# A change to a kernel

A Trainium2 kernel in raw Bass. Each change is traced through the code before it is run; then its result is given, and at the end why.

## The inputs

From the reference program:

~~~python
kernel_name = 'mk_adaln_ffn_d1_seqx_r8_44cdf5'
~~~

The reference program's inputs, by name, type and shape:

~~~text
x: float32 [32, 128, 128]
itok_B_0_15: int32 [32]
L0_cond_fc1_w: float32 [512, 128]
L0_cond_fc1_b: float32 [512]
L0_cond_fc2_w: float32 [96, 512]
L0_cond_fc2_b: float32 [96]
L0_cond_experts_w: float32 [16, 32, 512]
L0_cond_experts_b: float32 [16, 32]
L0_ffn_router_w: float32 [8, 128]
L0_ffn_expert_w1: float32 [8, 512, 128]
L0_ffn_expert_w2: float32 [8, 128, 512]
~~~

## The kernel

This version passes the check below. Parts that the changes do not touch are left out, as marked.

~~~python
from contextlib import ExitStack
from itertools import accumulate
import concourse.bass as bass
from concourse import mybir
F32 = mybir.dt.float32
F32R = mybir.dt.float32r
BF16 = mybir.dt.bfloat16
I32 = mybir.dt.int32
ALU = mybir.AluOpType
ACT = mybir.ActivationFunctionType
AX = mybir.AxisListType.X
P = 128
SEQS = 32
TOKENS = SEQS * P
HID = 512
FB = HID // P
GB = FB // 2
PART = 32
SHARED = P - PART
CEXP = 16
EXP = 8
TOPK = 2
TILE = 512
RPT = TILE // P
CHUNKS = TOKENS // TILE
UNIT = TILE // 2
ROOM = TOKENS // UNIT + 1
MAXU = TOKENS // UNIT
ROW = P + 4
NO_ROW = 1 << 24
FILL_ROW = (EXP * ROOM + 1) * UNIT
FAR = 1 << 20
PIECES = (2, 2) + (4,) * (CHUNKS - 1)
NP = len(PIECES)
LAST = NP - 1
FIRST = (0, *accumulate(PIECES))
LIST_PIECE = (5, 7, LAST)
LIST_WIDE = (3, 4, 9)
NARROW = 7
WIDE = sum(LIST_WIDE)
TILES = WIDE + NARROW
LIST_START = (0, *accumulate(LIST_WIDE))
MAXF = TOKENS // TILE
for _n in (0, 1):
    assert TOPK * FIRST[LIST_PIECE[_n] + 1] * P - EXP * (TILE - 1) > (LIST_START[_n + 1] - 1) * TILE
assert (TOPK * TOKENS + EXP * (UNIT - 1)) // UNIT <= 2 * WIDE + NARROW and NARROW == EXP - 1
XB, YB, WB, PB, RB = 3, 4, 3, 3, 3
def blocks(t):
    return RPT if t < WIDE else RPT // 2
def scattered(t):
    return sum(blocks(i) for i in range(t % 2, t + 1, 2))
def loads_of_cexp(p):
    return sum(PIECES[p % 2:p + 1:2])
def wait(eng, sem, value):
    if value > 0:
        eng.wait_ge(sem, value)
def build(nc, xT, x, itok, fc1T, fc1_b, fc2T, fc2_b, cexpT, cexp_b, routerT, w1T, w2T, out):
    slots = nc.dram_tensor("slots", (FILL_ROW + TILE, ROW), F32, kind="Internal").ap()
    results = nc.dram_tensor("results", (TOPK * TOKENS, P), F32, kind="Internal").ap()
    with ExitStack() as ctx:
        def sb(name, shape, dt=F32):
            return ctx.enter_context(nc.sbuf_tensor(name, shape, dt))
        def ps(name, shape):
            return ctx.enter_context(nc.psum_tensor(name, shape, F32))
        def sem(name):
            return ctx.enter_context(nc.semaphore(name))
        def at(name, shape, offset, dt=F32):
            return nc.alloc_sbuf_tensor_at(name, shape, dt, offset=offset)
        def aligned():
            return (nc.sbuf_base + 31) // 32 * 32
        base = aligned()
        sb("stage", [P, 3 * TOKENS])
        ends = tuple(base + 4 * n for n in accumulate(
            (2 * RPT * 4 * FB * PART, YB * TOPK * RPT * ROW, 2 * HID, 2 * RPT * P)))
        assert ends[-1] <= base + 12 * TOKENS
        cond = at("cond", [P, 2, RPT, 4, FB, PART], base)
        y_rows = at("y_rows", [P, YB, TOPK, RPT, ROW], ends[0])
        fc1 = at("fc1", [P, 2, HID], ends[1], F32R)
# ... lines 79 to 96 left out
        hs_raw = at("hs_raw", [P, 2, 2, GB, GB * TILE], base)
        yT = sb("yT", [P, TILE])
        rows = sb("rows", [P, RB, RPT, P])
        picked = sb("picked", [P, PB, RPT, ROW])
        filler = sb("filler", [P, RPT, ROW])
        ident = sb("ident", [P, P])
        router = sb("router", [P, EXP])
        fc1_bias = sb("fc1_bias", [P, FB])
        bias = sb("bias", [P, P])
        hot = sb("hot", [P, SEQS])
        ones_b = sb("ones_b", [P, P], BF16)
        before = sb("before", [P, P], BF16)
# ... lines 109 to 127 left out
        itok_f = sb("itok_f", [P, SEQS])
        top = sb("top", [P, RPT, EXP])
        top_exp = sb("top_exp", [P, RPT, EXP], mybir.dt.uint32)
        gap = sb("gap", [P, 2, RPT])
        chosen = sb("chosen", [P, RPT, TOPK, EXP], BF16)
# ... lines 133 to 141 left out
        over = sb("over", [P, EXP, MAXU])
        full_of = sb("full_of", [P, EXP])
        upto = sb("upto", [P, EXP])
        below = sb("below", [P, EXP])
        left = sb("left", [P, EXP])
        taken = [sb(f"taken{n}", [P, EXP]) for n in range(3)]
        origin = sb("origin", [P, EXP])
        jump = sb("jump", [P, EXP])
        passed = sb("passed", [P, MAXU, EXP])
        skipped = sb("skipped", [P, MAXU, EXP])
        where_f = sb("where_f", [P, MAXU])
        where_t = sb("where_t", [P, MAXU])
        owner_f = sb("owner_f", [P, MAXU])
        units = sb("units", [P, EXP])
        odd = sb("odd", [P, EXP])
        odds = sb("odds", [P, 1])
        where_i = sb("where_i", [P, TILES], I32)
        owner_i = sb("owner_i", [P, TILES], I32)
        end_i = sb("end_i", [P, EXP], I32)
        back_row = sb("back_row", [P, TILES, RPT], I32)
        back_gate = sb("back_gate", [P, TILES, RPT])
        hp = ps("hp", [P, GB, GB * TILE])
        dd = ps("dd", [P, 2, RPT, P])
        tr = ps("tr", [P, RPT, P])
        misc = ps("misc", [P, TILE])
        dn, dx = (dd[:, n, :, :].rearrange("p r d -> p (r d)") for n in range(2))
        def scored(r):
            return tr[:, 0, r * EXP:(r + 1) * EXP]
        def ranked(r0, r1):
            return misc[:, 0:EXP * (RPT + 1)].rearrange("p (e r) -> p e r", r=RPT + 1)[:, :, r0:r1]
        def turned(r):
            return tr[:, r, :] if r < RPT // 2 else misc[:, r * P:(r + 1) * P]
        s_const, s_ones, s_filler, s_bias0, s_itok0 =\
            (sem(n) for n in ("s_const", "s_ones", "s_filler", "s_bias0", "s_itok0"))
        s_itok, s_itoks, s_fc1, s_fc1b, s_fc2, s_router, s_biasin =\
            (sem(n) for n in ("s_itok", "s_itoks", "s_fc1", "s_fc1b", "s_fc2", "s_router", "s_biasin"))
        s_x = [sem(f"s_x{n}") for n in range(XB)]
        s_cexp = [sem(f"s_cexp{n}") for n in range(2)]
        s_fc1hi, s_fc1lo, s_fc2all = (sem(n) for n in ("s_fc1hi", "s_fc1lo", "s_fc2all"))
        s_raw = [sem(f"s_raw{n}") for n in range(EXP)]
        s_whi, s_wlo = (sem(n) for n in ("s_whi", "s_wlo"))
        a_xhi, a_xlo, a_up, a_gelu, a_bias, a_down =\
            (sem(n) for n in ("a_xhi", "a_xlo", "a_up", "a_gelu", "a_bias", "a_down"))
        a_y, a_turn, a_yT, a_score, a_copy, a_gap, a_gate, a_either, a_rank, a_slot =\
            (sem(n) for n in ("a_y", "a_turn", "a_yT", "a_score", "a_copy", "a_gap", "a_gate", "a_either", "a_rank",
                              "a_slot"))
        s_chain = sem("s_chain")
        s_go = sem("s_go")
        s_spread = [sem(f"s_spread{n}") for n in range(NP)]
        s_list, s_end, s_fillout = (sem(n) for n in ("s_list", "s_end", "s_fillout"))
        s_pick = [sem(f"s_pick{n}") for n in range(PB)]
        s_w1 = [sem(f"s_w1{n}") for n in range(WB)]
        s_w2 = [sem(f"s_w2{n}") for n in range(WB)]
        c_in, c_xhi, c_xlo, c_up, c_gelu, c_hi, c_lo, c_down, c_flat, c_turn, c_rows_act, c_rows_dve =\
# ... lines 196 to 203 left out
        def raw_of(e):
            return ffn_raw[:, e, :, 1, :]
        def by_token(rows3):
            return rows3.rearrange("s p d -> (s p d)").rearrange("(c p n) -> p c n", p=P, n=TILE)
        def by_block(group, width):
            return group.rearrange("p (n t) -> p n t", t=TILE)[:, :, 0:width]
        block_ctx = ctx.enter_context(nc.Block())
        @block_ctx.sync
        def _(sp):
            def load_x(p):
                wait(sp, a_up, FB * (p - XB + 1))
                sp.dma_start(xs_raw[:, p % XB, 1, 0:PIECES[p] * P], xT[:, FIRST[p] * P:FIRST[p + 1] * P])\
                  .then_inc(s_x[p % XB], 16)
            def load_cexp(p):
                wait(sp, a_down, p - 1)
                for r in range(PIECES[p]):
                    e = sp.value_load(itok_row[0:1, FIRST[p] + r:FIRST[p] + r + 1], min_val=0, max_val=CEXP - 1)
                    sp.dma_start(cond[:, p % 2, r, 3, :, :].rearrange("p f c -> p (f c)"),
                                 cexpT[bass.ds(e, 1), :, :].rearrange("e p n -> p (e n)"))\
                      .then_inc(s_cexp[p % 2], 16)
            def load_expert(e):
                for n, w in enumerate((w1T, w2T)):
                    sp.dma_start(raw_of(e)[:, n, :], w[:, e, :]).then_inc(s_raw[e], 16)
# ... lines 227 to 246 left out
            def write_filler(e):
                n = RPT if e == EXP - 1 else RPT // 2
                row = sp.value_load(end_i[0:1, e:e + 1], min_val=e * ROOM * UNIT, max_val=e * ROOM * UNIT + TOKENS)
                sp.dma_start(slots[bass.ds(row, n * P), :].rearrange("(p r) w -> p (r w)", p=P),
                             filler[:, 0:n, :].rearrange("p r w -> p (r w)")).then_inc(s_fillout, 16)
            def landed(p0, p1):
                for p in range(p0, p1):
                    sp.wait_ge(s_spread[p], 16 * TOPK * PIECES[p])
            def pick(t):
                row = sp.value_load(where_i[0:1, t:t + 1], min_val=0, max_val=FILL_ROW)
                wait(sp, c_xlo, t - PB + 1)
                sp.dma_start(picked[:, t % PB, 0:blocks(t), :].rearrange("p r w -> p (r w)"),
                             slots[bass.ds(row, blocks(t) * P), :].rearrange("(p r) w -> p (r w)", p=P))\
                  .then_inc(s_pick[t % PB], 16)
            def load_raw(dst, w, n, e, sems):
                sp.dma_start(dst[:, n, 0, :], w[:, bass.ds(e, 1), :].rearrange("p e n -> p (e n)"))\
                  .then_inc(sems[n], 16)
            def load_weights(dst, which, n, e, sems):
                sp.dma_start(dst[:, n, :, :].rearrange("p h n -> p (h n)").bitcast(F32),
                             ffn[:, bass.ds(e, 1), which, :, :].rearrange("p e h n -> p (e h n)").bitcast(F32))\
                  .then_inc(sems[n], 16)
            def load_w1(t):
                wait(sp, c_up, 2 * (t - WB + 1))
                if t < WIDE:
                    load_weights(w1, 0, t % WB, owners[t], s_w1)
                else:
                    load_raw(w1_raw, w1T, t % WB, owners[t], s_w1)
            def load_w2(t):
                wait(sp, c_down, t - WB + 1)
                if t < WIDE:
                    load_weights(w2, 1, t % WB, owners[t], s_w2)
                else:
                    load_raw(w2_raw, w2T, t % WB, owners[t], s_w2)
            owners = []
            for t in range(TILES):
# ... lines 282 to 285 left out
                for n in range(3):
                    if t == LIST_START[n]:
                        sp.wait_ge(s_list, n + 1)
                        landed(LIST_PIECE[n - 1] + 1 if n else 0, LIST_PIECE[n] + 1)
                        sp.sem_inc(s_go, 1)
                owners.append(sp.value_load(owner_i[0:1, t:t + 1], min_val=0, max_val=EXP - 1))
# ... lines 292 to 294 left out
                load_w1(t)
                if t and t not in LIST_START[1:3]:
                    load_w2(t - 1)
                if t == 4:
# ... lines 299 to 303 left out
                if t == LIST_START[2]:
                    sp.wait_ge(a_up, FB * NP)
                    sp.wait_ge(a_down, NP)
                    sp.wait_ge(a_copy, NP)
# ... lines 308 to 318 left out
        def _(pool):
# ... lines 320 to 349 left out
            shared = cond[:, 0, 0, 0:3, :, :].rearrange("p g f c -> p (g f c)").unsqueeze(1)\
                .to_broadcast((P, 2, FB * SHARED))
            for n, r in ((1, 0), (0, 2), (1, 2)):
                pool.tensor_copy(cond[:, n, r:r + 2, 0:3, :, :].rearrange("p r g f c -> p r (g f c)"), shared)\
                    .then_inc(s_fc2all, 1)
            for p in range(NP):
                pool.wait_ge(a_copy, p + 1)
                pool.wait_ge(a_gate, TOPK * (p + 1))
                pool.wait_ge(a_slot, p + 1)
                for r in range(PIECES[p]):
                    for k in range(TOPK):
                        n = r * TOPK + k
# ... lines 362 to 364 left out
            for t in range(TILES):
                pool.wait_ge(c_rows_act, t + 1)
                pool.wait_ge(c_rows_dve, min(t + 1, WIDE))
                for r in range(blocks(t)):
                    if t and r == blocks(t) // 2:
                        pool.wait_ge(s_zout[(t - 1) % 2], 16 * scattered(t - 1))
                        pool.sem_inc(s_done, 1)
# ... lines 372 to 378 left out
        def _(act):
# ... lines 380 to 385 left out
            act.dma_start(bias[CEXP:CEXP + 1, 0:SHARED], fc2_b).then_inc(s_biasin, 16)
            act.dma_start(router[:, :], routerT).then_inc(s_router, 16)
            act.wait_ge(s_ones, 1)
            act.activation(warm[:, :], ones_f[:, 0:1], ACT.Gelu)
            def fc1_high(g):
                cols = slice(g * GB * P, (g + 1) * GB * P)
                act.activation(fc1[:, 0, cols], fc1_raw[:, cols], ACT.Copy).then_inc(s_fc1hi, 1)
            def x_high(p):
                act.wait_ge(s_x[p % XB], 16 * (p // XB + 1))
                cols = slice(0, PIECES[p] * P)
                act.activation(xs[:, p % XB, 0, cols], xs_raw[:, p % XB, 1, cols], ACT.Copy)\
                   .then_inc(a_xhi, 1)
            def gelu(p, f):
                act.wait_ge(a_up, FB * p + f + 1)
                wait(act, a_down, p - 1)
                g, n = f // GB, f % GB
                cols = slice(n * TILE, n * TILE + PIECES[p] * P)
                act.activation(hs_raw[:, p % 2, 1, g, cols], hp[:, g, cols], ACT.Gelu,
                               bias=fc1_bias[:, f:f + 1]).then_inc(a_gelu, 1)
            def y_first(p):
                act.wait_ge(a_down, p + 1)
                if p >= YB:
                    act.wait_ge(s_spread[p - YB], 16 * TOPK * PIECES[p - YB])
                n = PIECES[p]
                act.activation(y_rows[:, p % YB, 0, 0:n, 0:P], dd[:, p % 2, 0:n, :], ACT.Copy).then_inc(a_y, 1)
            def y_turned(p):
                act.wait_ge(a_turn, p + 1)
                wait(act, a_score, p)
                n = PIECES[p]
                act.activation(yT[:, 0:n * P], tr[:, 0:n, :].rearrange("p r d -> p (r d)"), ACT.Copy).then_inc(a_yT, 1)
            def lean(p):
                act.wait_ge(a_gap, p + 1)
                n = PIECES[p]
                for k in range(TOPK):
                    act.activation(y_rows[:, p % YB, k, 0:n, P + 1:P + 2].rearrange("p r w -> p (r w)"),
                                   gap[:, p % 2, 0:n], ACT.Tanh, scale=0.5 - k).then_inc(a_gate, 1)
            def expert_high(e):
                act.wait_ge(s_raw[e], 32)
                act.activation(ffn[:, e, :, 0, :], raw_of(e), ACT.Copy).then_inc(s_whi, 1)
            def picked_high(t):
                act.wait_ge(c_in, t + 1)
                wait(act, c_up, 2 * (t - XB + 1))
                width = blocks(t) * P
                to = xs[:, (NP + t) % XB, 0, 0:width] if t < WIDE else xs_raw[:, (NP + t) % XB, 0, 0:width]
                act.activation(to, dx[:, 0:width], ACT.Copy).then_inc(c_xhi, 1)
            def tile_gelu(t, g):
                act.wait_ge(c_up, 2 * t + g + 1)
                wait(act, c_down, t - 1)
                width = blocks(t) * P
                act.activation(by_block(hs_raw[:, (NP + t) % 2, 1, g, :], width),
                               by_block(hp[:, g, :], width), ACT.Gelu).then_inc(c_gelu, 1)
            def tile_high(t, g):
                act.wait_ge(c_gelu, 2 * t + g + 1)
                width = blocks(t) * P
                act.activation(by_block(hs[:, (NP + t) % 2, 0, g, :], width),
                               by_block(hs_raw[:, (NP + t) % 2, 1, g, :], width), ACT.Copy)\
                   .then_inc(c_hi, 1)
            def rows_act(t):
                act.wait_ge(c_turn, t + 1)
                wait(act, s_done, t - RB + 1)
                for r in range(RPT // 2):
                    ins = act.activation(rows[:, t % RB, r, :], turned(r), ACT.Copy, scale=back_gate[:, t, r:r + 1])
                ins.then_inc(c_rows_act, 1)
            act.wait_ge(s_fc1, 16)
            fc1_high(0)
            x_high(0)
            fc1_high(1)
            act.wait_ge(s_fc1b, 16)
            for p in range(NP):
                for f in range(FB):
                    gelu(p, f)
                if p:
                    y_turned(p - 1)
                if p + 1 < NP:
                    x_high(p + 1)
                else:
                    picked_high(0)
                if 1 <= p <= EXP:
                    expert_high(p - 1)
                if p:
                    lean(p - 1)
                y_first(p)
            tile_gelu(0, 0)
            y_turned(LAST)
            tile_high(0, 0)
            picked_high(1)
            tile_gelu(0, 1)
            tile_high(0, 1)
            tile_gelu(1, 0)
            lean(LAST)
            picked_high(2)
            tile_high(1, 0)
            tile_gelu(1, 1)
            tile_high(1, 1)
            for t in range(2, TILES):
                tile_gelu(t, 0)
                if t + 1 < TILES:
                    picked_high(t + 1)
                if t < WIDE:
                    tile_high(t, 0)
                rows_act(t - 2)
                tile_gelu(t, 1)
                if t < WIDE:
                    tile_high(t, 1)
            rows_act(TILES - 2)
            rows_act(TILES - 1)
        @block_ctx.vector
        def _(dve):
            links = [0]
            def link(ins):
                links[0] += 1
                ins.then_inc(s_chain, 1)
                dve.wait_ge(s_chain, links[0])
            def fc1_low(g):
                dve.wait_ge(s_fc1hi, g + 1)
                cols = slice(g * GB * P, (g + 1) * GB * P)
                dve.tensor_tensor(fc1[:, 1, cols], fc1_raw[:, cols], fc1[:, 0, cols].bitcast(F32),
                                  ALU.subtract).then_inc(s_fc1lo, 1)
            def x_low(p):
                dve.wait_ge(a_xhi, p + 1)
                cols = slice(0, PIECES[p] * P)
                dve.tensor_tensor(xs[:, p % XB, 1, cols], xs_raw[:, p % XB, 1, cols],
                                  xs[:, p % XB, 0, cols].bitcast(F32), ALU.subtract).then_inc(a_xlo, 1)
            def bias_of(p):
                wait(dve, a_down, p - 1)
                n = PIECES[p]
                dve.tensor_tensor(own_bias[:, p % 2, 0:n, :],
                                  hot[:, FIRST[p]:FIRST[p + 1]].unsqueeze(2).to_broadcast((P, n, P)),
                                  bias[:, :].unsqueeze(1).to_broadcast((P, n, P)), ALU.mult).then_inc(a_bias, 1)
            def y_second(p):
                dve.wait_ge(a_y, p + 1)
                b, n = p % YB, PIECES[p]
                c, r0 = FIRST[p] // RPT, FIRST[p] % RPT
                dve.tensor_copy(y_rows[:, b, :, 0:n, P:P + 1].bitcast(I32).rearrange("p k r w -> p k (r w)"),
                                result_row[:, c, :, r0:r0 + n])
                dve.tensor_copy(y_rows[:, b, 1, 0:n, 0:P], y_rows[:, b, 0, 0:n, 0:P]).then_inc(a_copy, 1)
            def flat_of(per_expert):
                return per_expert[:, :, :].rearrange("p e r -> p (e r)")
            def choose(p):
                dve.wait_ge(a_score, p + 1)
                n = PIECES[p]
                for r in range(n):
                    ins = dve.max(top[:, r, :], scored(r))
                link(ins)
                for r in range(n):
                    ins = dve.max_index(top_exp[:, r, :], top[:, r, :], scored(r))
                link(ins)
            def mark(p):
                n = PIECES[p]
                wait(dve, a_gate, TOPK * (p - 1))
                dve.tensor_tensor(gap[:, p % 2, 0:n], top[:, 0:n, 0], top[:, 0:n, 1], ALU.subtract).then_inc(a_gap, 1)
                link(dve.tensor_tensor(
                    chosen[:, 0:n, :, :], exp_f[:, :].unsqueeze(1).unsqueeze(1).to_broadcast((P, n, TOPK, EXP)),
                    top_exp[:, 0:n, 0:TOPK].unsqueeze(3).to_broadcast((P, n, TOPK, EXP)), ALU.is_equal))
                wait(dve, a_rank, p)
                link(dve.tensor_tensor(either[:, :, 0:n], chosen[:, 0:n, 0, :].rearrange("p r e -> p e r"),
                                       chosen[:, 0:n, 1, :].rearrange("p r e -> p e r"), ALU.add))
                dve.tensor_tensor_scan(flat_of(ahead)[:, 1:], flat_of(again)[:, :-1], flat_of(either)[:, :-1], 0.0,
                                       ALU.mult, ALU.add).then_inc(a_either, 1)
            def place_pairs(p):
                dve.wait_ge(a_rank, p + 1)
                n = PIECES[p]
                link(dve.tensor_tensor(place[:, 0:n, :], ranked(0, n).rearrange("p e r -> p r e"),
                                       run[:, p, :].unsqueeze(1).to_broadcast((P, n, EXP)), ALU.add))
                link(dve.tensor_tensor(place_c[:, 0:n, :, :],
                                       place[:, 0:n, :].unsqueeze(2).to_broadcast((P, n, TOPK, EXP)),
                                       chosen[:, 0:n, :, :], ALU.mult))
                dve.tensor_tensor(run[:, p + 1, :], ranked(n, n + 1).rearrange("p e r -> p (e r)"), run[:, p, :], ALU.add)
                link(dve.tensor_reduce(slot_f[:, 0:n * TOPK], place_c[:, 0:n, :, :].rearrange("p r k e -> p (r k) e"),
                                       AX, ALU.add))
                dve.tensor_copy(slot[:, p, 0:n * TOPK], slot_f[:, 0:n * TOPK]).then_inc(a_slot, 1)
            def list_tiles(cols, counts, per):
# ... lines 558 to 569 left out
            def take(n, have, got):
                link(dve.tensor_tensor_scan(upto[:, :], ones_f[:, :], have, 0.0, ALU.mult, ALU.add))
                link(dve.tensor_tensor(below[:, :], upto[:, :], have, ALU.subtract))
                link(dve.tensor_scalar(left[:, :], below[:, :], -1.0, float(n), ALU.mult, ALU.add))
                link(dve.scalar_tensor_tensor(got, left[:, :], 0.0, have, ALU.max, ALU.min))
                link(dve.scalar_tensor_tensor(origin[:, :], below[:, :], -float(TILE), room[:, :], ALU.mult, ALU.add))
            def early_counts(i):
                link(dve.tensor_tensor(count[:, :], run[:, LIST_PIECE[i] + 1, :], room[:, :], ALU.subtract))
                link(dve.tensor_tensor(over[:, :, 0:MAXF], count[:, :].unsqueeze(2).to_broadcast((P, EXP, MAXF)),
                                       full[:, :].unsqueeze(1).to_broadcast((P, EXP, MAXF)), ALU.is_ge))
                link(dve.tensor_reduce(full_of[:, :], over[:, :, 0:MAXF], AX, ALU.add))
                if i:
                    link(dve.tensor_tensor(full_of[:, :], full_of[:, :], taken[0][:, :], ALU.subtract))
                take(LIST_WIDE[i], full_of[:, :], taken[2 * i][:, :])
            def early_list(i):
                if i:
                    link(dve.scalar_tensor_tensor(origin[:, :], taken[0][:, :], float(TILE), origin[:, :],
                                                  ALU.mult, ALU.add))
                    link(dve.tensor_tensor(taken[1][:, :], taken[0][:, :], taken[2][:, :], ALU.add))
                list_tiles(slice(LIST_START[i], LIST_START[i + 1]), upto[:, :], 0)
                dve.sem_inc(s_list, 1)
# ... lines 591 to 608 left out
            def narrow_list():
                link(dve.scalar_tensor_tensor(odd[:, :], taken[2][:, :], -2.0, units[:, :], ALU.mult, ALU.add))
                link(dve.tensor_tensor_scan(upto[:, :], ones_f[:, :], odd[:, :], 0.0, ALU.mult, ALU.add))
                link(dve.tensor_tensor(below[:, :], upto[:, :], odd[:, :], ALU.subtract))
                link(dve.scalar_tensor_tensor(origin[:, :], below[:, :], -float(UNIT), room[:, :], ALU.mult, ALU.add))
                link(dve.tensor_tensor(left[:, :], taken[1][:, :], taken[2][:, :], ALU.add))
                link(dve.scalar_tensor_tensor(origin[:, :], left[:, :], float(TILE), origin[:, :], ALU.mult, ALU.add))
                list_tiles(slice(WIDE, TILES), upto[:, :], 1)
                dve.sem_inc(s_list, 1)
            def expert_low(e):
                dve.wait_ge(s_whi, e + 1)
                dve.tensor_tensor(ffn[:, e, :, 1, :], raw_of(e), ffn[:, e, :, 0, :].bitcast(F32), ALU.subtract)\
                   .then_inc(s_wlo, 1)
            def picked_low(t):
                dve.wait_ge(c_xhi if t < WIDE else c_in, t + 1)
                n, width = blocks(t), blocks(t) * P
                dve.tensor_copy(back_row[:, t, 0:n], picked[:, t % PB, 0:n, P:P + 1].bitcast(I32)
                                .rearrange("p r w -> p (r w)"))
                ins = dve.tensor_scalar(back_gate[:, t, 0:n], picked[:, t % PB, 0:n, P + 1:P + 2]
                                        .rearrange("p r w -> p (r w)"), 0.5, 0.5, ALU.mult, ALU.add)
                if t < WIDE:
                    ins = dve.tensor_tensor(xs[:, (NP + t) % XB, 1, 0:width], dx[:, 0:width],
                                            xs[:, (NP + t) % XB, 0, 0:width].bitcast(F32), ALU.subtract)
                ins.then_inc(c_xlo, 1)
            def tile_low(t, g):
                dve.wait_ge(c_hi, 2 * t + g + 1)
                width = blocks(t) * P
                u = (NP + t) % 2
                dve.tensor_tensor(by_block(hs[:, u, 1, g, :], width), by_block(hs_raw[:, u, 1, g, :], width),
                                  by_block(hs[:, u, 0, g, :], width).bitcast(F32), ALU.subtract).then_inc(c_lo, 1)
            def flat(t):
                dve.wait_ge(c_down, t + 1)
                wait(dve, c_turn, t)
                width = blocks(t) * P
                dve.tensor_copy(yT[:, 0:width], dn[:, 0:width]).then_inc(c_flat, 1)
            def rows_dve(t):
                dve.wait_ge(c_turn, t + 1)
                wait(dve, s_done, t - RB + 1)
                for r in range(RPT // 2, RPT):
                    ins = dve.tensor_scalar(rows[:, t % RB, r, :], turned(r), back_gate[:, t, r:r + 1], None, ALU.mult)
                ins.then_inc(c_rows_dve, 1)
            fc1_low(0)
            x_low(0)
            fc1_low(1)
            dve.wait_ge(s_const, 16)
            dve.tensor_copy(part_f[:, :], part_i[:, :])
            dve.wait_ge(s_itoks, 16)
            link(dve.tensor_copy(itok_f[:, :], itok_all[:, :]))
            link(dve.tensor_scalar(hot[:, :], itok_f[:, :], part_f[:, 0:1], None, ALU.is_equal))
            dve.wait_ge(s_biasin, 32)
            bias_of(0)
            dve.tensor_copy(exp_f[:, :], exp_i[:, :])
            dve.tensor_copy(room[:, :], room_i[:, :])
            dve.tensor_copy(run[:, 0, :], room_i[:, :])
            dve.tensor_copy(fill[:, :], fill_i[:, :])
            dve.tensor_copy(full[:, :], full_i[:, :])
            dve.tensor_copy(tile_f[:, :], tile_i[:, :])
            dve.tensor_copy(step_f[:, :, :], step_i[:, :, :])
            dve.memset(jump[:, EXP - 1:EXP], float(FAR))
            for p in range(NP):
                if p >= 2:
                    place_pairs(p - 2)
                    if p - 2 == LIST_PIECE[0]:
                        early_counts(0)
                        early_list(0)
                if p:
                    y_second(p - 1)
                if p + 1 < NP:
                    bias_of(p + 1)
                if 2 <= p <= EXP:
                    expert_low(p - 2)
                if p + 1 < NP:
                    x_low(p + 1)
                else:
                    picked_low(0)
                if p:
                    choose(p - 1)
                    mark(p - 1)
            expert_low(EXP - 1)
            place_pairs(LAST - 1)
            early_counts(1)
            y_second(LAST)
            tile_low(0, 0)
            picked_low(1)
            choose(LAST)
            mark(LAST)
            tile_low(0, 1)
            early_list(1)
            place_pairs(LAST)
            dve.tensor_copy(end_i[:, :], run[:, NP, :]).then_inc(s_end, 1)
            picked_low(2)
            tile_low(1, 0)
            flat(0)
            tile_low(1, 1)
            for t in range(2, TILES):
                if t + 1 < TILES:
                    picked_low(t + 1)
                if t - 2 < WIDE:
                    rows_dve(t - 2)
                if t < WIDE:
                    tile_low(t, 0)
                flat(t - 1)
                if t < WIDE:
                    tile_low(t, 1)
                if t == 2:
                    last_list()
                if t == 3:
                    narrow_list()
            flat(TILES - 1)
            dve.wait_ge(s_xrows, 16)
            for c in range(CHUNKS):
                dve.wait_ge(s_z[c], 16)
                dve.tensor_tensor(z[:, c, 0, :], z[:, c, 0, :], z[:, c, 1, :], ALU.add).then_inc(s_sum, 1)
                dve.wait_ge(s_sum, c + 1)
                dve.tensor_tensor(z[:, c, 0, :], z[:, c, 0, :], x_rows[:, c, :], ALU.add)\
                   .then_inc(s_fin, 1)
        @block_ctx.tensor
        def _(pe):
            PASSES = ((0, 1), (1, 0), (0, 0))
            def up(p):
                pe.wait_ge(a_xlo, p + 1)
                width = PIECES[p] * P
                for f in range(FB):
                    g, n = f // GB, f % GB
                    if p == 0 and n == 0:
                        pe.wait_ge(s_fc1lo, g + 1)
                    for m, (w, v) in enumerate(PASSES):
                        mm = pe.matmul(hp[:, g, n * TILE:n * TILE + width], fc1[:, w, f * P:(f + 1) * P],
                                       xs[:, p % XB, v, 0:width], start=m == 0, stop=m == 2)
                    mm.then_inc(a_up, 1)
            def down_bias(p):
                pe.wait_ge(a_bias, p + 1)
                wait(pe, a_y, p - 1)
                n = PIECES[p]
                pe.matmul(dd[:, p % 2, 0:n, :].rearrange("p r d -> p (r d)"), ones_f[:, 0:1].to_broadcast((P, P)),
                          own_bias[:, p % 2, 0:n, :].rearrange("p r d -> p (r d)"), start=True, stop=False)
            def down(p, r0, r1):
                if r0 == 0:
                    pe.wait_ge(a_gelu, FB * (p + 1))
                    pe.wait_ge(s_cexp[p % 2], 16 * loads_of_cexp(p))
                for r in range(r0, r1):
                    for f in range(FB):
                        g, n = f // GB, f % GB
                        mm = pe.matmul(dd[:, p % 2, r, :], hs_raw[:, p % 2, 1, g, n * TILE + r * P:n * TILE + (r + 1) * P],
                                       cond[:, p % 2, r, :, f, :], start=False,
                                       stop=r == PIECES[p] - 1 and f == FB - 1)
                if r1 == PIECES[p]:
                    mm.then_inc(a_down, 1)
            def turn_y(p):
                pe.wait_ge(a_y, p + 1)
                for r in range(PIECES[p]):
                    mm = pe.transpose(tr[:, r, :], y_rows[:, p % YB, 0, r, 0:P], ident[:, :])
                mm.then_inc(a_turn, 1)
            def score(p):
                pe.wait_ge(a_yT, p + 1)
                for r in range(PIECES[p]):
                    mm = pe.matmul(scored(r), yT[:, r * P:(r + 1) * P], router[:, :], start=True, stop=True)
                mm.then_inc(a_score, 1)
            def rank(p):
                pe.wait_ge(a_either, p + 1)
                wait(pe, a_slot, p)
                n = PIECES[p]
                pe.matmul(ranked(0, n + 1), before[:, :], either[:, :, 0:n + 1], start=True, stop=False)
                pe.matmul(ranked(0, n + 1), ones_b[:, :], ahead[:, :, 0:n + 1], start=False, stop=True)\
                  .then_inc(a_rank, 1)
            def keep_clock(n):
                wide = ones_b[:, :].unsqueeze(1).to_broadcast((P, TILE // P, P))
                with pe.Fori(0, n):
                    pe.matmul(hp[:, 0, 0:TILE], ones_b[:, :], wide, start=True, stop=True)
            def turn_in(t):
                pe.wait_ge(s_pick[t % PB], 16 * (t // PB + 1))
                if t == 0:
                    pe.wait_ge(a_y, NP - 1)
                wait(pe, c_xlo, t)
                if t > WIDE:
                    pe.wait_ge(c_xhi, t)
                for r in range(blocks(t)):
                    mm = pe.transpose(dx[:, r * P:(r + 1) * P], picked[:, t % PB, r, 0:P], ident[:, :])
                mm.then_inc(c_in, 1)
            def tile_up(t, g):
                if g == 0:
                    pe.wait_ge(c_xlo if t < WIDE else c_xhi, t + 1)
                    pe.wait_ge(s_w1[t % WB], 16 * (t // WB + 1))
                wait(pe, c_gelu, 2 * (t - 1) + g + 1)
                width, x = blocks(t) * P, (NP + t) % XB
                for n in range(GB):
                    f = g * GB + n
                    to, cols = hp[:, g, n * TILE:n * TILE + width], slice(f * P, (f + 1) * P)
                    if t < WIDE:
                        for m, (w, v) in enumerate(PASSES):
                            mm = pe.matmul(to, w1[:, t % WB, w, cols], xs[:, x, v, 0:width], start=m == 0, stop=m == 2)
                    else:
                        mm = pe.matmul(to, w1_raw[:, t % WB, 0, cols], xs_raw[:, x, 0, 0:width], start=True, stop=True)
                mm.then_inc(c_up, 1)
            def tile_down(t, g):
                pe.wait_ge(c_lo if t < WIDE else c_gelu, 2 * t + g + 1)
                if g == 0:
                    pe.wait_ge(s_w2[t % WB], 16 * (t // WB + 1))
                    wait(pe, c_flat, t)
                width, h = blocks(t) * P, (NP + t) % 2
                for n in range(GB):
                    f = g * GB + n
                    cols, rows_of = slice(f * P, (f + 1) * P), slice(n * TILE, n * TILE + width)
                    first, last = f == 0, f == FB - 1
                    if t < WIDE:
                        for m, (w, v) in enumerate(PASSES):
                            mm = pe.matmul(dn[:, 0:width], w2[:, t % WB, w, cols], hs[:, h, v, g, rows_of],
                                           start=first and m == 0, stop=last and m == 2)
                    else:
                        mm = pe.matmul(dn[:, 0:width], w2_raw[:, t % WB, 0, cols], hs_raw[:, h, 1, g, rows_of],
                                       start=first, stop=last)
                if g == 1:
                    mm.then_inc(c_down, 1)
            def turn_out(t):
                pe.wait_ge(c_flat, t + 1)
                wait(pe, c_rows_act, t)
                wait(pe, c_rows_dve, min(t, WIDE))
                for r in range(blocks(t)):
                    mm = pe.transpose(turned(r), yT[:, r * P:(r + 1) * P], ident[:, :])
                mm.then_inc(c_turn, 1)
            pe.wait_ge(s_ones, 2)
            keep_clock(14)
            for p in range(NP):
                up(p)
                if p == 1:
                    pe.wait_ge(s_const, 18)
                if p:
                    turn_y(p - 1)
                down_bias(p)
                if p == 0:
                    pe.wait_ge(s_fc2, 32)
                elif p < 4:
                    pe.wait_ge(s_fc2all, (0, 1, 2, 3)[p])
                if p == LAST:
                    turn_in(0)
                down(p, 0, 1)
                if p:
                    if p == 1:
                        pe.wait_ge(s_router, 16)
                    score(p - 1)
                down(p, 1, PIECES[p])
                if p:
                    rank(p - 1)
            tile_up(0, 0)
            turn_y(LAST)
            turn_in(1)
            tile_up(0, 1)
            score(LAST)
            tile_up(1, 0)
            turn_in(2)
            tile_down(0, 0)
            rank(LAST)
            tile_up(1, 1)
            tile_down(0, 1)
            pe.wait_ge(a_slot, NP)
            for t in range(2, TILES):
                tile_up(t, 0)
                if t + 1 < TILES:
                    turn_in(t + 1)
                turn_out(t - 2)
                tile_down(t - 1, 0)
                tile_up(t, 1)
                tile_down(t - 1, 1)
            turn_out(TILES - 2)
            tile_down(TILES - 1, 0)
            tile_down(TILES - 1, 1)
            turn_out(TILES - 1)
def kernel(x, itok_B_0_15, L0_cond_fc1_w, L0_cond_fc1_b, L0_cond_fc2_w, L0_cond_fc2_b,
           L0_cond_experts_w, L0_cond_experts_b, L0_ffn_router_w, L0_ffn_expert_w1, L0_ffn_expert_w2):
    import numpy as np
    import concourse.bacc as bacc
    from concourse.bass_utils import run_bass_kernel_spmd
    x = np.ascontiguousarray(x)
    arrays = {
# ... lines 883 to 885 left out
        "fc1T": np.asarray(L0_cond_fc1_w).T,
        "fc1_b": np.asarray(L0_cond_fc1_b).reshape(FB, P).T,
        "fc2T": np.asarray(L0_cond_fc2_w).reshape(SHARED // PART, PART, FB, P).transpose(3, 0, 2, 1)
                  .reshape(P, SHARED * FB),
        "fc2_b": np.asarray(L0_cond_fc2_b).reshape(1, SHARED),
        "cexpT": np.asarray(L0_cond_experts_w).reshape(CEXP, PART, FB, P).transpose(0, 3, 2, 1)
                   .reshape(CEXP, P, FB * PART),
        "cexp_b": np.asarray(L0_cond_experts_b),
        "routerT": np.asarray(L0_ffn_router_w).T,
        "w1T": np.asarray(L0_ffn_expert_w1).transpose(2, 0, 1),
        "w2T": np.asarray(L0_ffn_expert_w2).reshape(EXP, P, FB, P).transpose(3, 0, 2, 1).reshape(P, EXP, HID),
    }
    arrays = {"in_" + k: np.ascontiguousarray(v) for k, v in arrays.items()}
    nc = bacc.Bacc("TRN2", target_bir_lowering=False, num_devices=1)
    args = [nc.dram_tensor(k, v.shape, mybir.dt.from_np(v.dtype), kind="ExternalInput").ap()
            for k, v in arrays.items()]
    out = nc.dram_tensor("out", (SEQS, P, P), F32, kind="ExternalOutput").ap()
    build(nc, *args, out)
    r = run_bass_kernel_spmd(nc, [arrays], core_ids=[0])
    return r.results[0]["out"]
~~~

## The check

Each version is built for the chip and then run in the instruction-level simulator with its race detector on. The run must end, and the outputs must be finite and agree with the reference within bounds. A version can fail by a data race, a semaphore race, a deadlock, NaN or inf, wrong values, a read of memory that it has not written, or a refusal by the build. The simulator fills memory that was never written with NaN and refuses most reads of bytes that still belong to an earlier tile.

## Change 1, to the kernel above

~~~diff
--- before.py
+++ after.py
@@ -45,6 +45,7 @@
     assert TOPK * FIRST[LIST_PIECE[_n] + 1] * P - EXP * (TILE - 1) > (LIST_START[_n + 1] - 1) * TILE
 assert (TOPK * TOKENS + EXP * (UNIT - 1)) // UNIT <= 2 * WIDE + NARROW and NARROW == EXP - 1
 XB, YB, WB, PB, RB = 3, 4, 3, 3, 3
+SOON = 4
 def blocks(t):
     return RPT if t < WIDE else RPT // 2
 def scattered(t):
@@ -165,8 +166,9 @@
         tr = ps("tr", [P, RPT, P])
         misc = ps("misc", [P, TILE])
         dn, dx = (dd[:, n, :, :].rearrange("p r d -> p (r d)") for n in range(2))
-        def scored(r):
-            return tr[:, 0, r * EXP:(r + 1) * EXP]
+        def scored(p, r):
+            c = EXP * (RPT + 1) + (p % 2 * RPT + r) * EXP
+            return misc[:, c:c + EXP]
         def ranked(r0, r1):
             return misc[:, 0:EXP * (RPT + 1)].rearrange("p (e r) -> p e r", r=RPT + 1)[:, :, r0:r1]
         def turned(r):
@@ -451,24 +453,28 @@
             x_high(0)
             fc1_high(1)
             act.wait_ge(s_fc1b, 16)
-            for p in range(NP):
-                for f in range(FB):
-                    gelu(p, f)
-                if p:
-                    y_turned(p - 1)
+            for p in range(NP + 1):
+                if p < NP:
+                    for f in range(FB):
+                        gelu(p, f)
+                if p - 3 >= SOON:
+                    lean(p - 3)
+                if p >= 2:
+                    y_turned(p - 2)
                 if p + 1 < NP:
                     x_high(p + 1)
-                else:
-                    picked_high(0)
                 if 1 <= p <= EXP:
                     expert_high(p - 1)
+                if 0 <= p - 2 < SOON:
+                    lean(p - 2)
                 if p:
-                    lean(p - 1)
-                y_first(p)
+                    y_first(p - 1)
+            picked_high(0)
             tile_gelu(0, 0)
             y_turned(LAST)
             tile_high(0, 0)
             picked_high(1)
+            lean(LAST - 1)
             tile_gelu(0, 1)
             tile_high(0, 1)
             tile_gelu(1, 0)
@@ -525,10 +531,10 @@
                 dve.wait_ge(a_score, p + 1)
                 n = PIECES[p]
                 for r in range(n):
-                    ins = dve.max(top[:, r, :], scored(r))
+                    ins = dve.max(top[:, r, :], scored(p, r))
                 link(ins)
                 for r in range(n):
-                    ins = dve.max_index(top_exp[:, r, :], top[:, r, :], scored(r))
+                    ins = dve.max_index(top_exp[:, r, :], top[:, r, :], scored(p, r))
                 link(ins)
             def mark(p):
                 n = PIECES[p]
@@ -665,29 +671,36 @@
             dve.tensor_copy(tile_f[:, :], tile_i[:, :])
             dve.tensor_copy(step_f[:, :, :], step_i[:, :, :])
             dve.memset(jump[:, EXP - 1:EXP], float(FAR))
-            for p in range(NP):
+            for p in range(NP + 1):
+                if 0 <= p - 3 < SOON:
+                    place_pairs(p - 3)
                 if p >= 2:
-                    place_pairs(p - 2)
-                    if p - 2 == LIST_PIECE[0]:
-                        early_counts(0)
-                        early_list(0)
-                if p:
-                    y_second(p - 1)
+                    y_second(p - 2)
+                if p - 3 >= SOON:
+                    choose(p - 3)
+                    mark(p - 3)
                 if p + 1 < NP:
                     bias_of(p + 1)
-                if 2 <= p <= EXP:
+                if 1 <= p - 1 < EXP:
                     expert_low(p - 2)
                 if p + 1 < NP:
                     x_low(p + 1)
-                else:
-                    picked_low(0)
-                if p:
-                    choose(p - 1)
-                    mark(p - 1)
-            expert_low(EXP - 1)
+                if 0 <= p - 2 < SOON:
+                    choose(p - 2)
+                    mark(p - 2)
+                if p - 3 >= SOON:
+                    place_pairs(p - 3)
+                    if p - 3 == LIST_PIECE[0]:
+                        early_counts(0)
+                        early_list(0)
+                if p == LAST:
+                    expert_low(EXP - 1)
+            y_second(LAST)
+            picked_low(0)
+            choose(LAST - 1)
+            mark(LAST - 1)
             place_pairs(LAST - 1)
             early_counts(1)
-            y_second(LAST)
             tile_low(0, 0)
             picked_low(1)
             choose(LAST)
@@ -732,6 +745,8 @@
                     g, n = f // GB, f % GB
                     if p == 0 and n == 0:
                         pe.wait_ge(s_fc1lo, g + 1)
+                    if p:
+                        pe.wait_ge(a_gelu, FB * (p - 1) + f + 1)
                     for m, (w, v) in enumerate(PASSES):
                         mm = pe.matmul(hp[:, g, n * TILE:n * TILE + width], fc1[:, w, f * P:(f + 1) * P],
                                        xs[:, p % XB, v, 0:width], start=m == 0, stop=m == 2)
@@ -762,7 +777,7 @@
             def score(p):
                 pe.wait_ge(a_yT, p + 1)
                 for r in range(PIECES[p]):
-                    mm = pe.matmul(scored(r), yT[:, r * P:(r + 1) * P], router[:, :], start=True, stop=True)
+                    mm = pe.matmul(scored(p, r), yT[:, r * P:(r + 1) * P], router[:, :], start=True, stop=True)
                 mm.then_inc(a_score, 1)
             def rank(p):
                 pe.wait_ge(a_either, p + 1)
@@ -828,29 +843,37 @@
                 mm.then_inc(c_turn, 1)
             pe.wait_ge(s_ones, 2)
             keep_clock(14)
-            for p in range(NP):
-                up(p)
+            for p in range(NP + 1):
+                if p < NP:
+                    up(p)
+                if p == 0:
+                    continue
                 if p == 1:
                     pe.wait_ge(s_const, 18)
-                if p:
-                    turn_y(p - 1)
-                down_bias(p)
-                if p == 0:
                     pe.wait_ge(s_fc2, 32)
-                elif p < 4:
-                    pe.wait_ge(s_fc2all, (0, 1, 2, 3)[p])
-                if p == LAST:
-                    turn_in(0)
-                down(p, 0, 1)
-                if p:
-                    if p == 1:
+                elif p <= 4:
+                    pe.wait_ge(s_fc2all, p - 1)
+                if p >= 2:
+                    turn_y(p - 2)
+                down_bias(p - 1)
+                if p >= 2 and p - 2 < SOON:
+                    down(p - 1, 0, 1)
+                    if p == 2:
                         pe.wait_ge(s_router, 16)
-                    score(p - 1)
-                down(p, 1, PIECES[p])
-                if p:
-                    rank(p - 1)
+                    score(p - 2)
+                    down(p - 1, 1, PIECES[p - 1])
+                    rank(p - 2)
+                else:
+                    down(p - 1, 0, PIECES[p - 1] // 2)
+                    if p - 3 >= SOON:
+                        rank(p - 3)
+                    down(p - 1, PIECES[p - 1] // 2, PIECES[p - 1])
+                    if p >= 2:
+                        score(p - 2)
+            turn_in(0)
             tile_up(0, 0)
             turn_y(LAST)
+            rank(LAST - 1)
             turn_in(1)
             tile_up(0, 1)
             score(LAST)
~~~

### Trace

1. The hunks, in order.
   - `SOON = 4` is new.
   - `scored(p, r)` moves from `tr` to `misc`, columns 40 + (p%2*4+r)*8.
   - ACT loop: NP+1 trips. `y_turned(p-2)`, `lean(p-2)` and `y_first(p-1)` each shift a trip later, and `lean(p-3)` two trips. `picked_high(0)` follows the loop, and `lean(LAST-1)` comes after `picked_high(1)`.
   - `choose` uses the new `scored`.
   - DVE loop: NP+1 trips, with `place_pairs(p-3)`, `y_second(p-2)`, and `choose`/`mark` of p-2 or p-3. The tail is reordered.
   - `up` gains a wait on `a_gelu`.
   - `score` writes the new columns.
   - PE loop: `up(p)` precedes `down(p-1)`. `score(p-2)` is followed by `rank(p-2)` early on, and later by `rank(p-3)` one trip on. `turn_in(0)` and `rank(LAST-1)` move to the tail.

2. Constants. CHUNKS = 8, so NP = 9, LAST = 8, PIECES = (2,2,4,4,4,4,4,4,4), and LIST_PIECE = (5,7,8). The score columns end before 40 + 7*8 + 8 = 104 of 512. `ranked` uses columns 0..39, and `turned(2..3)` uses 256..511. No bytes overlap between scores and ranks. All of `misc` is one 2 KiB bank.

3. Does `up(p)` overwrite `hp` before Gelu reads it? It now precedes `down(p-1)`, which used to carry the `a_gelu` wait. The new line `pe.wait_ge(a_gelu, FB * (p - 1) + f + 1)` covers each f in turn: for p=1, f=0 it needs 1, which is gelu(0,0). Each (g,n) is its own bank, so this is ordered.

4. `dd` banks. `down_bias(p-1)` still has `wait(pe, a_y, p - 1)` in its own index, so dd[:, p%2] has been read. `turn_in(0)` writes `dx` = dd[1], last used by piece 7. It waits for `a_y` 8, which is y_first(7). `dn` = dd[0] is first written by `tile_down(0, 0)`, after `turn_y(LAST)` has waited for `a_y` 9. Closed.

5. `tr` and `yT`. `turn_y(p)` follows `score(p-1)` on PE, and that score waited for `a_yT` p, so `tr` has been read. `y_turned` waits for `a_score` p before it rewrites `yT`. Closed.

6. Does the new order deadlock?
   - Trip 2: PE score(0) needs y_turned(0) at ACT trip 2. That needs turn_y(0), which needs y_first(0) at ACT trip 1. That needs down(0) at PE trip 1. `rank(0)` needs mark(0) at DVE trip 2.
   - Trip 7: ACT `lean(4)` needs mark(4) at DVE trip 7, after score(4) of PE trip 6. PE `rank(4)` needs `a_either` 5 from the same mark, and `a_slot` 4 from place_pairs(3) at DVE trip 6. DVE `bias_of(8)` waits for `a_down` 7, which follows rank(4), but mark(4) stands before it.
   - Trip 9: y_first(8) needs s_spread[4], hence place_pairs(4) at DVE trip 7 and lean(4) at ACT trip 7.
   - Tail: rank(7) needs mark(7), after picked_low(0), which needs picked_high(0), after turn_in(0). `mark(7)` waits for `a_gate` 12, reached by lean(5). `mark(8)` waits for 14, reached by lean(6). No cycle shows in the printed lines. The sync loader's placement of loads is left out.

7. DVE scratch. Trip 6 has place_pairs(3) and no mark. Trip 7 runs choose(4), mark(4), place_pairs(4), so `chosen` is not overwritten early. `gap[p%2]` is held by the `a_gate` wait. expert_low runs 0..6 on trips 2..8 and 7 at p == 8, after expert_high(7) of ACT trip 8. early_counts(0) follows place_pairs(5), and early_counts(1) follows place_pairs(7). Counts agree.

8. Score slots by bytes. score(p) reuses the columns of p-2. Before score(6) at PE trip 8, `rank(5)` waited for `a_either` 6, so choose(4) is over. Before score(5), rank(4) waited for choose(4). Byte reuse is safe. Each `start=True` of a score clears bits over the bank, but the two matmuls of `rank` are adjacent on PE, so no group is broken.

9. Is the bank itself safe? The Trainium skill's PSUM page says a TensorE write and a VectorE read in one bank and quadrant at the same time raise PSUM_COLLISION even on disjoint columns, and that guarding goes by bank. The DVE readers of `misc` are `choose` (scores) and `place_pairs` (`ranked(0, n)` and `ranked(n, n + 1)`). PE writers are score and rank.
   - rank(p) waits for `a_slot` p and `a_either` p+1, so it is ordered after both kinds of earlier reads.
   - score(p) waits only for `a_yT` p+1. Does that imply place_pairs(p-1)? Take p=1. PE trip 3 order is up(3) (x_low(3), DVE trip 2), turn_y(1) (y_first(1)), down_bias(2) (bias_of(2), DVE trip 1), down(2,0,1), score(1). ACT before y_turned(1) waits for mark(0) through lean(0). place_pairs(0) is first in DVE trip 3 and raises only `a_slot`, which nothing ahead of score(1) awaits on PE or ACT.

10. A later case, p=5. PE trip 7 runs down(6,0,2), rank(4), down(6,2,4), score(5). DVE trip 7 runs mark(4), bias_of(8), x_low(8), place_pairs(4). bias_of(8) waits for `a_down` 7, the end of down(6,2,4), directly before score(5). x_low(8) waits for x_high(8), which ACT issues right after y_turned(5). So place_pairs(4) reads `ranked` from `misc` near the moment score(5) writes `misc`, and neither waits for the other. PE's next wait on `a_slot` 5 is in rank(5), after score(5). In the tail, score(8) against place_pairs(7) is open as well: tile_up(0,1) and turn_in(1) wait for no `a_slot`.

11. Was this bank guarded before? Scores lived in `tr`, and only rank wrote `misc` in the loop, with `wait(pe, a_slot, p)`. The line `pe.wait_ge(a_slot, NP)` ahead of the tile loop guards columns 256..511 from readers of columns 0..39, which only makes sense bank-wise. The change breaks that discipline.

12. Weighing. Waits, byte reuse and counts hold in the printed lines. The open fault is the score write against the `place_pairs` read in the one bank of `misc`, present from piece 1 on. Byte ranges are disjoint, so a detector working purely by bytes would let it through and values would be right. The forecast is a PSUM bank conflict reported as a race.

Verdict before the run: it fails with a data race (chance of passing: 30 in 100).

### Result

The version failed with a data race.

~~~text
PsumBankConflict: PSUM bank conflict (core 0): PE WRITE(misc) and the earlier DVE READ(misc) both use PSUM bank 7, partitions 0-31, and nothing orders them: the earlier instruction is DVE instruction #35 and engine PE is only synchronized with DVE instructions through #32.
Prior Instruction I-2788 : DVE TensorTensor wait:S[s_chain]>=8 out=[dt.float32@run_set+8:[[80, 128], [1, 8]]] in=[dt.float32@misc_set+2:[[512, 128], [5, 8]], dt.float32@run_set:[[80, 128], [1, 8]]] op=AluOpType.add 
Current Instruction I-3648 :  PE Matmult wait:S[a_yT]>=2 out=[dt.float32@misc_set+72:[[512, 128], [1, 8]]] in=[dt.float32@router_set:[[8, 128], [1, 8]], dt.float32@yT_set:[[512, 128], [1, 128]]] start_tensor_calc=True stop_tensor_calc=True tile_size=(128, 128) tile_position=(0, 0) 
~~~

## Trying a fix

Steps 9 to 11 found it. I-2788 is the run update of place_pairs(0): misc_set+2, step 5, is ranked(2, 3). I-3648 is score(1): column 72 = 40 + 4*8, waiting for a_yT 2. Score needs rank's wait, a_slot p, which orders choose(p-1) and place_pairs(p-1) for every piece.

~~~diff
--- before.py
+++ after.py
@@ -777,4 +777,5 @@
             def score(p):
                 pe.wait_ge(a_yT, p + 1)
+                wait(pe, a_slot, p)
                 for r in range(PIECES[p]):
                     mm = pe.matmul(scored(p, r), yT[:, r * P:(r + 1) * P], router[:, :], start=True, stop=True)
~~~

The bank is then used in turn: score, choose, rank, place_pairs, next score. The risk is a deadlock. score(5) needs place_pairs(4), which needs rank(4), bias_of(8) and x_low(8); rank(4) and the down(6) that bias_of(8) awaits precede it, and x_high(8) needs only score(4). score(7) needs rank(6), and score(8) needs rank(7) and picked_low(0), all fed earlier. No cycle shows; left-out loads and later tile code keep some doubt. Chance of passing: 88 in 100.

The patched version passed the check.

The pass confirms that waiting for `a_slot` p cures the fault and closes no cycle; the patched version was not run on a chip. The patch gives up the overlap of `score(p)` with `place_pairs(p-1)`. "x_high(8) needs only score(4)" is false: ACT first runs `lean(4)` and `y_turned(5)`, which wait for `a_gap` 5 and `a_turn` 6.

## Why change 1 failed

The deciding rule is to guard PSUM by bank × quadrant and not by address. It stands in the message and on the Trainium skill's PSUM page, which reports measured collisions at disjoint columns, with wrong read data and status 1004. A chip is therefore exposed whenever the two accesses overlap in time. Before the change, scores lay in the bank of `tr`, and `rank`, the loop's one writer of `misc`, waited for `a_slot` p.

The trace in hindsight. The forecast of a failure was right, and step 9 decided it: nothing ahead of `score(1)` awaits `a_slot`. The result settles the doubt left in step 12, since the detector works by bank here and not by bytes alone. Step 10's further pairs, `score(5)` with `place_pairs(4)` and `score(8)` with `place_pairs(7)`, follow from the same missing wait but were not reached by the failing run; the patched version orders them by the same line. Step 9's list of who uses `misc` is complete only for the pieces: in the tile loop `turn_out` also writes that bank and `rows_dve` reads it. Its clause that `place_pairs(0)` raises only `a_slot` leaves out `s_chain`, which neither PE nor ACT awaits in the printed lines. Step 6's finding of no cycle leaned on left-out load placement. The patched version keeps the changed order, adds only one wait and ends, so the failing version's waits close no cycle either.

To carry over. When a change moves a PSUM result into free columns of a bank that another engine uses, list every access by other engines to that bank in the same quadrants, and check that each is ordered before or after the new accesses, whatever the columns.
